# A change to a kernel

A Trainium2 kernel in raw Bass. Each change is traced through the code before it is run; then its result is given, and at the end why.

## The inputs

The reference program's inputs, by name, type and shape:

~~~text
L0_attn_x: float32 [4, 1024, 128]
L0_attn_W_qkv: float32 [384, 128]
L0_attn_W_out: float32 [128, 128]
L0_ffn_w_freq_real: float32 [128, 128]
L0_ffn_w_freq_imag: float32 [128, 128]
L0_ffn_bias: float32 [128]
L1_attn_Wq: float32 [8, 8]
L1_attn_Wk: float32 [8, 8]
L1_attn_Wv: float32 [8, 8]
L1_attn_Wu: float32 [128, 128]
L1_attn_bu: float32 [128]
L1_ffn_wg1: float32 [128, 32]
L1_ffn_bg1: float32 [32]
L1_ffn_wg2: float32 [32, 8]
L1_ffn_w_in: float32 [8, 128, 256]
L1_ffn_w_out: float32 [8, 256, 128]
~~~

## The kernel

This version passes the check below. Parts that the changes do not touch are left out, as marked.

~~~python
import numpy as np
import concourse.bass as bass
from concourse import mybir
from contextlib import ExitStack
FP32 = mybir.dt.float32
BF16 = mybir.dt.bfloat16
INT32 = mybir.dt.int32
ALU = mybir.AluOpType
ACT = mybir.ActivationFunctionType
AX = mybir.AxisListType
B, T, D = 4, 1024, 128
HEADS = 16
DH = D // HEADS
P = 128
TT = T // P
NT = B * TT
E, HID, G = 8, 256, 32
HJ = HID // P
EPS = 1e-5
SCALE = (DH ** -0.5, D ** -0.5)
GH = 4
GROUPS = HEADS // GH
PAIRS = GH // 2
ALL = B * GROUPS
GROUPS_ALL = 2 * ALL
# ... lines 26 to 33 left out
C_ID, C_COS, C_SIN, C_NSIN, C_MASK, C_HEAD, C_TIE, C_END = np.cumsum([0, P, P, P, P, 512, HEADS, 64])
BANK = 512
# ... lines 36 to 55 left out
        for p, k2, f2, col in pieces:
# ... lines 57 to 59 left out
PIECE_ENDS = [max(place(hh, kb, half)[0] for hh in range(GH)) for kb, half in PIECES]
# ... lines 61 to 72 left out
LINES = (
# ... lines 74 to 95 left out
    "uxxruruvxxuruuvvruuruvcrxuuuvOxuuHuvrurvxuxruurvcuurxvruuvruruuvruruuvruuuruvruuuwr",
    "uruvuvruuruvcruuuxxuuuvuHuOuuuvxvruruuvcuruurxvuruvurxuuvruruxruuurvruuvruw",
    "uxruvruvuruuvcruuruvOuruuvuruvuruvcuuHuvruruvuruuuvruruuuvruruuurvuruuwr",
    "uuvuruvruuvcruuurvOuruuvruxuruvuruvcxHuuvruruvuruuuvruruuuvruruuurvuruuwr",
    "uuvuruvruuvcruuurvOuruuvruuxxuuuvuvcHuruuvxruuvruuuvrxuruuvruuuruuruvxruwr",
    "uxuvruvuruxruvcruuurvuOuruuvruuvruuuvcruruuvHuvruruuvruuuruvruuuruvruruuw",
    "uruvuvruuruvcuruurvuOuruuvruuvruuuvcruruuvHuvruruuvruuuruvruuuruvruruuw",
# ... lines 103 to 109 stand in the diff
def preparation(layer, b):
    def halves(which):
        return [("project", layer, b, which, half) for half in (0, 1)]
    def split(which, step):
        return ("split", layer, b, which, step)
    steps = normalisation(2 * layer, b) + [("bias", 2, b)] * layer
    (q0, q1), (k0, k1), (v0, v1) = halves(0), halves(1), halves(2)
    stores = [("store", layer, b, which) for which in (0, 1)]
    if (layer, b) == (0, 0):
        return steps + [q0, q1, k0, k1] + [("part", which, step) for step in range(4) for which in (0, 1)] + stores + [v0, v1]
    return steps + [q0, q1, split(0, 0), k0, split(0, 1), k1, split(0, 2), v0, split(0, 3), v1, split(1, 0), split(1, 1),
                    stores[0], split(1, 2), split(1, 3), stores[1]]
def mixing(layer, b):
    return [("turn_att", layer, b, 0), ("turn_att", layer, b, 1), ("mix", layer, b)] + normalisation(1 + 2 * layer, b)
def steps_between():
    steps = []
    for b in range(B):
        steps += preparation(0, b)
    for b in range(B):
# ... lines 129 to 139 stand in the diff
        "u": [("unit", n, u) for n in range(GROUPS_ALL) for u in range(NU)],
        "r": [("score", n, s) for n in range(GROUPS_ALL) for s in range(len(SCORES))],
        "v": [("values", n, p) for n in range(GROUPS_ALL) for p in range(len(PIECES))],
        "H": [("shift", n) for n in range(GROUPS_ALL)],
        "O": [("out", n) for n in range(GROUPS_ALL)],
        "c": [("copy", n, half) for n in range(GROUPS_ALL) for half in (0, 1)],
        "w": [("rows", n) for n in range(GROUPS_ALL)],
# ... lines 147 to 152 left out
ORDER = whole_order()
RING = [x for x in ORDER if x[0] in ("score", "shift", "out", "mix", "ffn")]
RING_NUMBER = {item: number for number, item in enumerate(RING)}
IN_UNIT_BANKS = ("unit", "turn", "turn_att", "project", "gate", "logits")
UNIT_AT_ORDER = {item: number for number, item in enumerate(x for x in ORDER if x[0] in IN_UNIT_BANKS)}
# ... lines 158 to 164 left out
def at_norm(s, b):
    return NORM_NUMBER[s, b]
# ... lines 167 to 178 left out
        for bank in banks:
            latest[bank] = number + 1
    return out
RING_PLACES = ring_places()
# ... lines 183 to 189 left out
class Memory:
    def __init__(self, nc, ctx):
        def sb(name, shape, dt=FP32):
            return ctx.enter_context(nc.sbuf_tensor(name, shape, dt))
        self.x = sb("x", [P, NT, D])
        self.const = sb("const", [P, int(C_END)])
# ... lines 196 to 205 left out
        self.xn = sb("xn", [P, TT, D])
# ... lines 207 to 210 left out
        self.gate_g = sb("gate_g", [G, T])
        self.logits = sb("logits", [P, NT * E])
# ... lines 213 to 220 left out
        self.hidden = self.probs[:, 4:8, :]
        self.gate = self.probs[:, 8, :].rearrange("p (n c) -> p n c", c=NT * E)
        self.gate_pairs = self.probs[:, 0:4, :].rearrange("p n c -> p (n c)").rearrange("p (n i j) -> p n i j", n=2, j=E)
        self.xn_t_all = self.v[:, :, :].rearrange("p (b t) d -> p b (t d)", b=B)
# ... lines 225 to 232 left out
        self.w_in = sb("w_in", [P, E, HID])
        self.w_out = sb("w_out", [P, E, HJ, D])
        self.wg1 = sb("wg1", [P, G])
        self.bg1 = sb("bg1", [G, 1])
        self.wg2 = sb("wg2", [G, E])
        self.gate_col = sb("gate_col", [P, 3, NT])
        self.psum = ctx.enter_context(nc.psum_tensor("psum", [P, 8, BANK], FP32))
        self.q_dram = [nc.dram_tensor(f"q_split{n}", (HEADS, PARTS, DH, B * T), BF16, kind="Internal").ap() for n in (0, 1)]
        self.k_dram = [nc.dram_tensor(f"k_split{n}", (HEADS, PARTS, DH, B * T), BF16, kind="Internal").ap() for n in (0, 1)]
Q0, K0, V0, O0, Q1, K1, V1, O1, CIRC = range(9)
def past(count):
    return count + 1
# ... lines 245 to 251 stand in the diff
    loaded, head_loaded, repeated, made, used, half, ready = (
        sem(n) for n in ("setup_loaded", "setup_w8_loaded", "setup_w8_repeated", "setup_psum", "setup_evacuated",
                         "setup_half", "setup_ready"))
    x_loaded, own = sem("setup_x_loaded"), sem("setup_memset")
    with nc.Block() as block:
        @block.sync
        def _(sp):
            sp.dma_start(m.const[:, :], dram["consts"]).then_inc(loaded, 16)
            sp.dma_start(m.raw[:, 0:3, :], dram["L0_attn_W_qkv"].rearrange("(n o) c -> o n c", o=P)).then_inc(loaded, 16)
            sp.dma_start(m.raw[:, 3, :], dram["L0_attn_W_out"]).then_inc(loaded, 16)
            sp.dma_start(m.raw[:, 4, :], dram["L1_attn_Wu"]).then_inc(loaded, 16)
            sp.dma_start(m.raw[:, 5, :], dram["L0_ffn_w_freq_real"]).then_inc(loaded, 16)
            sp.dma_start(m.raw[:, 6, :], dram["L0_ffn_w_freq_imag"]).then_inc(loaded, 16)
            sp.dma_start(m.x[:, :, :], dram["L0_attn_x"].rearrange("b (t p) d -> p (b t) d", p=P)).then_inc(x_loaded, 16)
            for semaphore in phase_semaphores:
                sp.sem_inc(semaphore, 1)
            sp.wait_ge(x_loaded, 16)
        @block.scalar
        def _(act):
            for n, name in enumerate(("L1_attn_Wq", "L1_attn_Wk", "L1_attn_Wv")):
                act.dma_start(m.w8[:, n, :], dram[name]).then_inc(head_loaded, 16)
            act.dma_start(m.bias_ffn[:, :], dram["L0_ffn_bias"].rearrange("(a d) -> a d", a=1).broadcast_to([P, D])).then_inc(m.late_loaded, 16)
            act.dma_start(m.bias_u[:, :], dram["L1_attn_bu"].rearrange("(a d) -> a d", a=1).broadcast_to([P, D])).then_inc(m.late_loaded, 16)
            act.dma_start(m.wg1[:, :], dram["L1_ffn_wg1"]).then_inc(m.late_loaded, 16)
            act.dma_start(m.bg1[:, :], dram["L1_ffn_bg1"].rearrange("(g a) -> g a", a=1)).then_inc(m.late_loaded, 16)
            act.dma_start(m.wg2[:, :], dram["L1_ffn_wg2"]).then_inc(m.late_loaded, 16)
        @block.gpsimd
        def _(pool):
            nc.gpsimd.memset(m.vg[:, :, :, :, :], 0.0).then_inc(own, 1)
            nc.gpsimd.memset(m.block_max[:, :, :, :, :, :, :].rearrange("p n h e a i k -> p (n h e a i k)"), -3.0e38).then_inc(own, 1)
            k_words = m.k_rows[:, :, :, :].rearrange("p g h t -> p (g h t)").bitcast(FP32)
            pool.wait_ge(own, 2)
            for e in (0, 1):
                nc.gpsimd.memset(k_words[ROW_TILE * e + 32:ROW_TILE * (e + 1), :], TWO_ONES).then_inc(own, 1)
            pool.wait_ge(own, 4)
            nc.gpsimd.memset(m.vg[:, :, :, :, DH:DH + 1], 1.0).then_inc(own, 1)
            pool.wait_ge(own, 5)
        @block.vector
        def _(dve):
            dve.wait_ge(head_loaded, 3 * 16)
            for n in range(3):
                nc.vector.tensor_copy(m.w8r[:, n, :, :], m.w8[:, n, :].unsqueeze(1).broadcast_to([DH, HEADS, DH])).then_inc(repeated, 1)
            dve.wait_ge(loaded, 6 * 16)
            nc.vector.tensor_copy(m.ident_bf[:, :], ident).then_inc(ready, 1)
            nc.vector.tensor_copy(m.mask[:, :, :].rearrange("p a b -> p (a b)"), m.const[:, C_MASK:C_HEAD]).then_inc(ready, 1)
            dve.wait_ge(made, 1)
            nc.vector.tensor_copy(m.w[:, Q0:O0 + 1, :].rearrange("p a b -> p (a b)"), m.psum[:, 0, :]).then_inc(used, 1)
            dve.wait_ge(made, 2)
            for n in range(3):
                nc.vector.tensor_tensor(
                    m.w[:, Q1 + n, :].rearrange("p (h o) -> p h o", o=DH),
                    m.psum[:, 1, n * DH:(n + 1) * DH].unsqueeze(1).broadcast_to([P, HEADS, DH]),
                    m.const[:, C_HEAD:C_TIE].unsqueeze(2).broadcast_to([P, HEADS, DH]), ALU.mult).then_inc(used, 1)
            nc.vector.tensor_copy(m.w[:, O1, :], m.psum[:, 1, P:2 * P]).then_inc(used, 1)
            dve.wait_ge(made, 3)
            nc.vector.tensor_copy(m.dft[:, :, :].rearrange("p a b -> p (a b)"), m.psum[:, 2, 0:2 * P]).then_inc(half, 1)
            dve.wait_ge(made, 4)
            nc.vector.tensor_scalar(m.w[:, CIRC, :], m.psum[:, 3, 0:P], 1.0 / D, None, ALU.mult).then_inc(used, 1)
            dve.wait_ge(used, 6)
            dve.wait_ge(ready, 2)
        @block.tensor
        def _(pe):
            pe.wait_ge(loaded, 6 * 16)
            for n in range(4):
                last = nc.tensor.transpose(m.psum[:, 0, n * P:(n + 1) * P], m.raw[:, n, :], ident)
            last.then_inc(made, 1)
            pe.wait_ge(repeated, 3)
            for n in range(3):
                nc.tensor.matmul(m.psum[:, 1, n * DH:(n + 1) * DH], m.w8r[:, n, :, :].rearrange("o h c -> o (h c)"),
                                 ident[0:DH, 0:DH], start=True, stop=True)
            nc.tensor.transpose(m.psum[:, 1, P:2 * P], m.raw[:, 4, :], ident).then_inc(made, 1)
            real, imag = m.raw[:, 5, :], m.raw[:, 6, :]
            nc.tensor.matmul(m.psum[:, 2, 0:P], real, cos, start=True, stop=False)
            nc.tensor.matmul(m.psum[:, 2, 0:P], imag, sin, start=False, stop=True)
            nc.tensor.matmul(m.psum[:, 2, P:2 * P], imag, cos, start=True, stop=False)
            nc.tensor.matmul(m.psum[:, 2, P:2 * P], real, nsin, start=False, stop=True).then_inc(made, 1)
            pe.wait_ge(half, 1)
            nc.tensor.matmul(m.psum[:, 3, 0:P], m.dft[:, 0, :], cos, start=True, stop=False)
            nc.tensor.matmul(m.psum[:, 3, 0:P], m.dft[:, 1, :], nsin, start=False, stop=True).then_inc(made, 1)
# ... lines 331 to 341 stand in the diff
                    for d in (m.q_dram[layer], m.k_dram[layer]))
    for e in (0, 1):
        for first, count in ((0, 3), (3, 2), (5, 1)):
            at = ROW_TILE * e + first * DH
            engine.dma_start(m.q_rows[at:at + count * DH, g, :, :],
                             src_q[e, 0:count].rearrange("r d h t -> (r d) h t")).then_inc(rows_loaded[g], 16)
# ... lines 348 to 358 stand in the diff
        return slice(b * TT, (b + 1) * TT)
    def reciprocal_deviations(ops, engine, item):
        at, b = at_norm(*item[1:]), item[2]
        y, half, step = m.rstd[:, tokens(b)], m.newton[:, 1, :], m.newton[:, 2, :]
        ops.tensor_scalar(half, m.newton[:, 0, :], -0.5, None, ALU.mult).then_inc(polish, 1)
        ops.tensor_scalar(y, m.seed[:, at % 2, :].bitcast(FP32), SEED_SCALE, None, ALU.mult).then_inc(polish, 1)
        for n in range(NEWTON):
            engine.wait_ge(polish, past(POLISH * at + 4 * n + 2))
            ops.tensor_tensor(step, y, y, ALU.mult).then_inc(polish, 1)
            engine.wait_ge(polish, past(POLISH * at + 4 * n + 3))
            ops.tensor_tensor(step, step, half, ALU.mult).then_inc(polish, 1)
            engine.wait_ge(polish, past(POLISH * at + 4 * n + 4))
            ops.tensor_scalar(step, step, 1.5, None, ALU.add).then_inc(polish, 1)
            engine.wait_ge(polish, past(POLISH * at + 4 * n + 5))
            done = ops.tensor_tensor(y, y, step, ALU.mult)
            done.then_inc(polish if n + 1 < NEWTON else rstd_ready, 1)
    with nc.Block() as block:
        @block.sync
        def _(sp):
            for item in ORDER:
                kind = item[0]
                if kind == "store":
                    layer, b, which = item[1:]
                    if (layer, b) == (0, 0):
                        sp.wait_ge(cast_made, past(3 + which))
                        sp.wait_ge(rest_made, past(3 + which))
                    else:
                        sp.wait_ge(split_done, past(at_split(layer, b, which) + 1))
                    dest = (m.q_dram, m.k_dram)[which][layer].rearrange("h r d (b t) -> r b h d t", b=B)
                    heads, done = (slice(0, GH), first_stored) if (layer, b) == (0, 0) else (slice(0, HEADS), stored)
                    for part in range(PARTS):
                        sp.dma_start(dest[part, b, heads], m.parts[heads.start * DH:heads.stop * DH, which, part, :]).then_inc(done, 16)
                elif kind == "rows":
                    n = item[1]
                    if n == 0:
                        sp.wait_ge(first_stored, past(STORES))
                    else:
                        sp.wait_ge(stored, past(STORES * (n // GROUPS + 1)))
                    if n >= GROUPS:
                        sp.wait_ge(bank_filled, past(UNIT_AT_ORDER["unit", n - GROUPS, NU - 1] + 1))
                    load_rows(m, sp, n, rows_loaded)
                    if n == 0:
                        for which, dram_parts in enumerate((m.q_dram[0], m.k_dram[0])):
                            dest = dram_parts.rearrange("h r d (b t) -> r b h d t", b=B)
                            for part in range(PARTS):
                                sp.dma_start(dest[part, 0, GH:HEADS], m.parts[GH * DH:P, which, part, :]).then_inc(stored, 16)
                    if n == GROUPS:
                        sp.dma_start(m.w_in[:, :, :], dram["L1_ffn_w_in"].rearrange("e d h -> d e h")).then_inc(m.late_loaded, 16)
                        sp.dma_start(m.w_out[:, :, :, :], dram["L1_ffn_w_out"].rearrange("e (j h) d -> h e j d", h=P)).then_inc(m.late_loaded, 16)
                elif kind == "shift":
                    n = item[1]
                    sp.wait_ge(ring_read, past(RING_NUMBER[item] + 1))
                    for e in (0, 1):
# ... lines 412 to 417 stand in the diff
                sp.wait_ge(rows_loaded[g], past(ROW_LOADS * 2 * B))
            sp.wait_ge(m.late_loaded, (2 + 5) * 16)
        @block.tensor
        def _(pe):
            def rows_of(e, shifted):
                return slice(ROW_TILE * e, ROW_TILE * e + SHIFT_ROW + (SHIFT if shifted else 0))
            def ring_bank(item):
                bank, before = RING_PLACES[RING_NUMBER[item]]
                if before > 0:
                    pe.wait_ge(ring_read, past(before))
                return bank
            def unit_bank(item):
                number = UNIT_AT_ORDER[item]
                if number >= UNIT_DEPTH:
                    pe.wait_ge(bank_read, past(number - UNIT_DEPTH + 1))
                return UNIT_AT[number % UNIT_DEPTH]
            def scores(item):
# ... lines 435 to 440 left out
                for at, (pair, f, e) in enumerate(SCORES[s]):
                    col = 0
# ... lines 443 to 445 left out
                for col, at, pair, f, e, i, k0, w in sorted(pieces):
# ... lines 447 to 455 left out
                    done = nc.tensor.matmul(m.psum[:, bank, col:col + w], m.q_rows[rows_of(e, False), buf, pair, i * P:(i + 1) * P],
# ... lines 457 to 464 left out
            def outputs(item):
# ... lines 466 to 468 left out
                for t in range(TT):
                    done = nc.tensor.transpose(m.psum[:, bank + t // 4, t % 4 * P:(t % 4 + 1) * P],
                                               m.out_t[:, n % 2, t * P:(t + 1) * P], ident)
                done.then_inc(ring_filled, 1)
            def score_unit(item):
# ... lines 474 to 479 left out
                for pair, kb, half, col in PAIR_BANKS[u // 2]:
                    q0, w = queries(kb, half)
                    done = nc.tensor.matmul(m.psum[:, bank, col:col + w],
# ... lines 483 to 485 left out
            def values(item):
                n, piece = item[1:]
                kb, half = PIECES[piece]
                last = PIECE_ENDS[piece]
# ... lines 490 to 498 left out
                for hh in range(GH):
                    pb, col = place(hh, kb, half)
                    done = nc.tensor.matmul(
# ... lines 502 to 505 left out
            def turn(item, src):
                bank = unit_bank(item)
                for t in range(4):
                    done = nc.tensor.transpose(m.psum[:, bank, t * P:(t + 1) * P], src[:, 4 * item[3] + t, :], ident)
                done.then_inc(bank_filled, 1)
            def project(item):
# ... lines 512 to 515 left out
                if which < 2:
                    done = nc.tensor.matmul(m.psum[:, bank, :], weight, m.xn_t[:, half * BANK:(half + 1) * BANK], start=True, stop=True)
                else:
                    for t in range(4):
                        done = nc.tensor.matmul(m.psum[:, bank, t * P:(t + 1) * P], m.xn_t[:, half * BANK + t * P:half * BANK + (t + 1) * P],
                                                weight, start=True, stop=True)
                done.then_inc(bank_filled, 1)
            def project_tokens(item, src_t, weight):
                bank = ring_bank(item)
                for t in range(TT):
                    done = nc.tensor.matmul(m.psum[:, bank + t // 4, t % 4 * P:(t % 4 + 1) * P], src_t[:, t * P:(t + 1) * P],
                                            weight, start=True, stop=True)
                done.then_inc(ring_filled, 1)
            for item in ORDER:
# ... lines 530 to 554 left out
                elif kind == "ffn":
                    pe.wait_ge(bank_read, past(UNIT_AT_ORDER["turn", 1, item[1], 1] + 1))
                    project_tokens(item, m.xn_t, m.w[:, CIRC, :])
                elif kind == "gate":
                    b, half = item[1:]
                    pe.wait_ge(bank_read, past(UNIT_AT_ORDER["turn", 3, b, half] + 1))
                    bank = unit_bank(item)
                    nc.tensor.matmul(m.psum[0:G, bank, :], m.wg1[:, :], m.xn_t_all[:, b, half * BANK:(half + 1) * BANK],
                                     start=True, stop=True).then_inc(bank_filled, 1)
                elif kind == "logits":
                    b = item[1]
                    pe.wait_ge(bank_read, past(UNIT_AT_ORDER["gate", b, 1] + 1))
                    bank = unit_bank(item)
                    for t in range(TT):
# ... lines 569 to 574 stand in the diff
                number = UNIT_AT_ORDER[item]
                act.wait_ge(bank_filled, past(number + 1))
                nc.scalar.activation(out, m.psum[rows, UNIT_AT[number % UNIT_DEPTH], 0:columns], function, **more).then_inc(bank_read, 1)
            flat = m.probs[:, :, :].rearrange("p n c -> p (n c)")
            for index, item in enumerate(ORDER):
                kind = item[0]
                if kind == "unit":
                    n, u = item[1:]
                    if pieces_before_slot(n, u) > 0:
                        act.wait_ge(values_done, past(pieces_before_slot(n, u)))
                    at = (n * BANKS + u) % (2 * SLOTS) * BANK
                    evacuate(item, flat[:, at:at + BANK], ACT.Exp)
                elif kind == "copy":
                    n, half = item[1:]
                    act.wait_ge(values_done, past(NB * n + HALF_END[half] + 1))
# ... lines 590 to 609 left out
                elif kind == "project":
                    layer, b, which, half = item[1:]
                    if which < 2:
                        if (layer, b) == (0, 1):
                            act.wait_ge(rest_made, past(3 + which))
                        elif (layer, b) != (0, 0):
                            before = (layer * B + b - 1) // B, (b - 1) % B
                            act.wait_ge(split_done, past(at_split(*before, which) + 1))
                        evacuate(item, m.qk[:, which, half * BANK:(half + 1) * BANK], scale=(SCALE[layer], 1.0)[which])
                    else:
                        if layer == 1:
                            act.wait_ge(vg_ready, past(GROUPS * (b + 1)))
                        evacuate(item, m.v[:, tokens(b), :].rearrange("p t d -> p (t d)")[:, half * BANK:(half + 1) * BANK])
                elif kind == "part":
                    which, step = item[1:]
                    if step == 0:
                        act.wait_ge(bank_read, past(UNIT_AT_ORDER["project", 0, 0, which, 1] + 1))
                        nc.scalar.activation(m.parts[:, which, 0, :], m.qk[:, which, :], ACT.Copy).then_inc(cast_made, 1)
                    elif step == 2:
                        act.wait_ge(rest_made, past(which + 1))
                        nc.scalar.activation(m.parts[:, which, 1, :], m.qk[:, which, :], ACT.Copy).then_inc(cast_made, 1)
                elif kind == "gate":
                    b, half = item[1:]
                    if b > 0:
                        act.wait_ge(bank_filled, past(UNIT_AT_ORDER["logits", b - 1] + 1))
# ... lines 635 to 640 stand in the diff
            def lay_values(n):
                layer, b, g = n // ALL, n // GROUPS % B, n % GROUPS
                pool.wait_ge(bank_read, past(UNIT_AT_ORDER["project", layer, b, 2, 1] + 1))
                if n > 1:
                    pool.wait_ge(values_done, past(NB * (n - 1)))
                nc.gpsimd.tensor_copy(m.vg[:, n % 2, :, :, 0:DH], v[:, b, g]).then_inc(vg_ready, 1)
            split_steps = 0
            for index, item in enumerate(ORDER):
                kind = item[0]
                if kind == "unit":
# ... lines 651 to 657 left out
                    cols = masked_columns(pb)
# ... lines 659 to 672 left out
                elif kind == "norm" and not on_vector(*item[1:3]):
# ... lines 674 to 678 left out
                    for t in range(4 * half, 4 * half + 4):
                        n = b * TT + t
                        done = nc.gpsimd.tensor_scalar(m.xn[:, t, :], m.x[:, n, :], m.mv[:, n, 0:1], m.rstd[:, n:n + 1],
                                                       ALU.subtract, ALU.mult)
                    done.then_inc(normalised, 1)
                elif kind == "bias":
                    s, b = item[1:]
                    pool.wait_ge(normalised, past(2 * at_norm(s, b) + 2))
                    bias = (None, m.bias_ffn, m.bias_u)[s]
# ... lines 688 to 691 left out
                elif kind == "split":
                    layer, b, which, step = item[1:]
# ... lines 694 to 709 left out
        def _(dve):
# ... lines 711 to 739 left out
            def add(b, bank):
# ... lines 741 to 743 left out
            for index, item in enumerate(ORDER):
# ... lines 745 to 801 left out
                elif kind == "norm" and on_vector(*item[1:3]):
# ... lines 803 to 805 left out
                    if half == 0 and reader:
                        dve.wait_ge(bank_filled, past(UNIT_AT_ORDER[reader] + 1))
                    for t in range(4 * half, 4 * half + 4):
                        n = b * TT + t
                        done = nc.vector.tensor_scalar(m.xn[:, t, :], m.x[:, n, :], m.mv[:, n, 0:1], m.rstd[:, n:n + 1],
                                                       ALU.subtract, ALU.mult)
                    done.then_inc(normalised, 1)
                elif kind == "part":
                    which, step = item[1:]
                    if step == 1:
                        dve.wait_ge(cast_made, past(which + 1))
                        nc.vector.tensor_tensor(m.qk[:, which, :], m.qk[:, which, :], m.parts[:, which, 0, :], ALU.subtract).then_inc(rest_made, 1)
                    elif step == 3:
# ... lines 819 to 927 stand in the diff
            return ctx.enter_context(nc.semaphore(name))
        m = Memory(nc, ctx)
# ... lines 930 to 939 stand in the diff
    cos, sin = np.cos(angle), np.sin(angle)
    row = n[:, None] % ROW_TILE
    mask = np.concatenate([n[None, :] == row, n[None, :] == row + ROW_TILE,
                           np.where(n[None, :] > row, LOW, 0.0), np.where(n[None, :] > row + ROW_TILE, LOW, 0.0)], axis=1)
    head = (n[:, None] // DH == np.arange(HEADS)[None, :])
    e = np.arange(E)
    tie = np.broadcast_to((e[None, :] < e[:, None]).reshape(1, E * E), (P, E * E))
    return np.concatenate([np.eye(P), cos, sin, -sin, mask, head, tie], axis=1).astype(np.float32)
# ... lines 948 to 950 left out
def kernel(**inputs):
# ... lines 952 to 954 left out
    arrays, dram = {}, {}
    for name in INPUTS:
        a = np.ascontiguousarray(inputs[name])
        arrays[f"in_{name}"] = a
        dram[name] = nc.dram_tensor(f"in_{name}", a.shape, mybir.dt.from_np(a.dtype), kind="ExternalInput").ap()
    arrays["in_consts"] = constants()
    dram["consts"] = nc.dram_tensor("in_consts", arrays["in_consts"].shape, FP32, kind="ExternalInput").ap()
# ... lines 962 to 965 left out
~~~

## The check

Each version is built for the chip and then run in the instruction-level simulator with its race detector on. The run must end, and the outputs must be finite and agree with the reference within bounds. A version can fail by a data race, a semaphore race, a deadlock, NaN or inf, wrong values, a read of memory that it has not written, or a refusal by the build. The simulator fills memory that was never written with NaN and refuses most reads of bytes that still belong to an earlier tile.

## Change 1, to the kernel above

~~~diff
--- before.py
+++ after.py
@@ -103,7 +103,7 @@
     "uruvuvruuruvcuruurvuOuruuvruxruuuvruvcruxuvHruuruvruuvruuuruvruruuurvuruuwr",
     "uuvuruvruuvcruuurvOuruuvruuxxuuuvuvcHuruuvxruuvruuuvrxuruuvruuuruuruvxrur",
     "uxuvruvuruxruvcruuurvuOuruuvruuvruuuvcuuuvHuvuuuvuuuuvuuuuvuuu",
-    "uuvuvuuvcuuuvOuuuvvuuuvcuuuvuuuuvuuuuvuuuuvuuuuvuuuxxvvvcOxxxxxxxxxxxxxxxxxxx",
+    "uuvuvuuvcuuuvOuuuvvuuuvcuuuvuuuuvuuuuvuuuuvuuuuvuuuxxvvvcOxxxxxxxxxxxxxx",
 )
 def normalisation(s, b):
     return [("stats", s, b), ("rstd", s, b), ("norm", s, b, 0), ("norm", s, b, 1), ("turn", s, b, 0), ("turn", s, b, 1)]
@@ -129,11 +129,10 @@
         steps += mixing(0, b) + [("bias", 1, b), ("ffn", b)] + preparation(1, b)
     for b in range(B - 1):
         steps += mixing(1, b)
-    last = mixing(1, B - 1)
-    hidden = [[("gate", b, 0), ("gate", b, 1)] for b in range(B)]
-    logits = [("logits", b) for b in range(B)]
-    steps += hidden[0] + last[:7] + [logits[0]] + hidden[1] + [logits[1]] + hidden[2] + last[7:]
-    steps += [logits[2]] + hidden[3] + [logits[3]]
+    last = mixing(1, B - 1)[:-2]
+    hidden = [[("gate", b, 0), ("gate", b, 1)] for b in range(B - 1)]
+    logits = [("logits", b) for b in range(B - 1)]
+    steps += hidden[0] + last + [logits[0]] + hidden[1] + [logits[1]] + hidden[2] + [logits[2]]
     return steps
 def whole_order():
     streams = {
@@ -245,7 +244,6 @@
 def stand(engine, semaphore, value, passed):
     engine.wait_ge(semaphore, past(value))
     engine.sem_inc(passed, 1)
-EXPERT_SEMAPHORES = ("logits_moved", "gate_exp", "gate_step", "hidden_made", "gelu_done", "expert_made", "mixed", "stored")
 def setup(nc, m, dram, sem, phase_semaphores):
     ident = m.const[:, C_ID:C_COS]
     cos, sin, nsin = (m.const[:, c:c + P] for c in (C_COS, C_SIN, C_NSIN))
@@ -331,11 +329,16 @@
 SEMAPHORES = ("ring_filled", "ring_read", "shift_ready", "shift_loaded", "rows_loaded0", "rows_loaded1", "rows_loaded2",
               "rows_loaded3", "bank_filled", "bank_read", "masked", "values_done", "vg_ready", "out_copied", "den_ready",
               "max_step", "ln_step", "rstd_ready", "normalised", "biased", "cast_made", "rest_made",
-              "split_step", "split_done", "stored", "seed_made", "polish", "first_stored")
+              "split_step", "split_done", "stored", "seed_made", "polish", "first_stored",
+              "late_filled", "late_read", "logits_moved", "gate_exp", "gate_step", "gates_made", "hidden_made", "gelu_done",
+              "expert_made", "mixed", "out_stored")
 ROW_LOADS = 2 * (3 + len(K_PART)) * 16
 NEWTON = 3
 POLISH = 4 * NEWTON + 1
 SEED_SCALE = 2.0 ** -65 / 1.485
+GELUS = E * HJ
+LATE_TURN, LATE_GATE, LATE_LOGITS = 3, 4, 5
+LATE = B - 1
 def load_rows(m, engine, n, rows_loaded):
     layer, b, g = n // ALL, n // GROUPS % B, n % GROUPS
     src_q, src_k = (d.rearrange("(g h e) r d (b t) -> g b e r d h t", h=PAIRS, e=2, b=B)[g, b]
@@ -348,11 +351,13 @@
         for block, part in enumerate(K_PART):
             at = ROW_TILE * e + block * DH
             engine.dma_start(m.k_rows[at:at + DH, g, :, :], src_k[e, part]).then_inc(rows_loaded[g], 16)
-def pipeline(nc, m, dram, sems):
+def pipeline(nc, m, dram, out, sems):
     ring_filled, ring_read, shift_ready, shift_loaded = sems[0:4]
     rows_loaded = sems[4:4 + GROUPS]
     (bank_filled, bank_read, masked, values_done, vg_ready, out_copied, den_ready, max_step, ln_step,
-     rstd_ready, normalised, biased, cast_made, rest_made, split_step, split_done, stored, seed_made, polish, first_stored) = sems[4 + GROUPS:]
+     rstd_ready, normalised, biased, cast_made, rest_made, split_step, split_done, stored, seed_made, polish, first_stored,
+     late_filled, late_read, logits_moved, gate_exp, gate_step, gates_made, hidden_made, gelu_done,
+     expert_made, mixed, out_stored) = sems[4 + GROUPS:]
     NB = len(PIECES)
     ident = m.const[:, C_ID:C_COS]
     def tokens(b):
@@ -412,6 +417,11 @@
                         dst = m.q_rows[ROW_TILE * e + SHIFT_ROW:ROW_TILE * e + SHIFT_ROW + SHIFT, n % GROUPS, :, :]
                         sp.dma_start(dst.rearrange("s h (i t) -> s (h i) t", t=P),
                                      m.shift_t[32 * e:32 * e + 32, :]).then_inc(shift_loaded, 16)
+            with sp.Fori(0, B) as b:
+                sp.wait_ge(mixed, past(E * b + E))
+                sp.dma_start(out.rearrange("b (t p) d -> b p t d", p=P)[b],
+                             m.x[:, :, :].rearrange("p (b t) d -> p b t d", b=B)[:, b]).then_inc(out_stored, 16)
+            sp.wait_ge(out_stored, past(16 * B))
             sp.wait_ge(stored, past(STORES * 2 * B))
             sp.wait_ge(shift_loaded, past(32 * GROUPS_ALL))
             for g in range(GROUPS):
@@ -569,6 +579,69 @@
                         done = nc.tensor.matmul(m.psum[:, bank, t * E:(t + 1) * E], m.gate_g[:, t * P:(t + 1) * P], m.wg2[:, :],
                                                 start=True, stop=True)
                     done.then_inc(bank_filled, 1)
+            def hidden(b, e):
+                for j in range(HJ):
+                    pe.wait_ge(gelu_done, past(GELUS * b + HJ * (e - 1) + j + 1))
+                    hidden_half(b, e, j)
+            def hidden_half(b, e, j):
+                for half in (0, 1):
+                    done = nc.tensor.matmul(m.psum[:, 2 * j + half, :], m.w_in[:, e % E, j * P:(j + 1) * P],
+                                            m.xn_t_all[:, b + e // E, half * BANK:(half + 1) * BANK], start=True, stop=True)
+                done.then_inc(hidden_made, 1)
+            def expert(b, e):
+                bank = 4 + 2 * (e % 2)
+                pe.wait_ge(gelu_done, past(GELUS * b + HJ * (e + 1)))
+                for t in range(TT):
+                    for j in range(HJ):
+                        done = nc.tensor.matmul(m.psum[:, bank + t // 4, (t % 4) * P:(t % 4 + 1) * P],
+                                                m.hidden[:, 2 * (e % 2) + j, t * P:(t + 1) * P], m.w_out[:, e, j, :],
+                                                start=(j == 0), stop=(j == HJ - 1))
+                done.then_inc(expert_made, 1)
+            def pair_of(e):
+                pe.wait_ge(mixed, past(e - 1))
+                return 4 + 2 * (e % 2)
+            pe.wait_ge(bank_read, past(len(UNIT_AT_ORDER)))
+            pe.wait_ge(out_copied, past(2 * GROUPS_ALL))
+            pe.wait_ge(ring_read, past(len(RING)))
+            pe.wait_ge(m.late_loaded, (2 + 5) * 16)
+            for j in range(HJ):
+                hidden_half(0, 0, j)
+            for e in range(E):
+                if e == LATE_TURN:
+                    pe.wait_ge(normalised, past(2 * at_norm(3, LATE) + 2))
+                    bank = pair_of(e)
+                    for half in (0, 1):
+                        for t in range(4):
+                            done = nc.tensor.transpose(m.psum[:, bank + half, t * P:(t + 1) * P], m.xn[:, 4 * half + t, :], ident)
+                        done.then_inc(late_filled, 1)
+                elif e == LATE_GATE:
+                    pe.wait_ge(late_read, past(2))
+                    bank = pair_of(e)
+                    for half in (0, 1):
+                        nc.tensor.matmul(m.psum[0:G, bank + half, :], m.wg1[:, :], m.xn_t_all[:, LATE, half * BANK:(half + 1) * BANK],
+                                         start=True, stop=True).then_inc(late_filled, 1)
+                elif e == LATE_LOGITS:
+                    pe.wait_ge(late_read, past(4))
+                    bank = pair_of(e)
+                    for t in range(TT):
+                        done = nc.tensor.matmul(m.psum[:, bank, t * E:(t + 1) * E], m.gate_g[:, t * P:(t + 1) * P], m.wg2[:, :],
+                                                start=True, stop=True)
+                    done.then_inc(late_filled, 1)
+                hidden(0, e + 1)
+                if e == LATE_LOGITS:
+                    pe.wait_ge(late_read, past(5))
+                if e > 1:
+                    pe.wait_ge(mixed, past(e - 1))
+                expert(0, e)
+            def one_batch(b, last):
+                for e in range(E):
+                    if not (last and e == E - 1):
+                        hidden(b, e + 1)
+                    pe.wait_ge(mixed, past(E * b + e - 1))
+                    expert(b, e)
+            with pe.Fori(1, B - 1) as b:
+                one_batch(b, False)
+            one_batch(B - 1, True)
         @block.scalar
         def _(act):
             def evacuate(item, out, function=ACT.Copy, rows=slice(0, P), columns=BANK, **more):
@@ -635,6 +708,48 @@
                     evacuate(item, m.gate_g[:, half * BANK:(half + 1) * BANK], ACT.Gelu, rows=slice(0, G), bias=m.bg1[:, :])
                 elif kind == "logits":
                     evacuate(item, m.logits[:, item[1] * TT * E:(item[1] + 1) * TT * E], columns=TT * E)
+            def gelu(b, e):
+                for j in range(HJ):
+                    act.wait_ge(hidden_made, past(GELUS * b + HJ * e + j + 1))
+                    nc.scalar.activation(m.hidden[:, 2 * (e % 2) + j, :], m.psum[:, 2 * j:2 * j + 2, :].rearrange("p a b -> p (a b)"),
+                                         ACT.Gelu).then_inc(gelu_done, 1)
+            def exponentials(first, last, turn):
+                act.wait_ge(logits_moved, past(turn + 1))
+                cols = slice(first * TT * E, last * TT * E)
+                nc.scalar.activation(m.gate[:, 1, cols], m.gate[:, 0, cols], ACT.Exp).then_inc(gate_exp, 1)
+            act.wait_ge(values_done, past(NB * GROUPS_ALL))
+            gelu(0, 0)
+            for e in range(E):
+                bank = 4 + 2 * (e % 2)
+                if e == LATE_TURN:
+                    act.wait_ge(vg_ready, past(GROUPS_ALL))
+                    for half in (0, 1):
+                        act.wait_ge(late_filled, past(half + 1))
+                        nc.scalar.activation(m.xn_t_all[:, LATE, half * BANK:(half + 1) * BANK], m.psum[:, bank + half, :],
+                                             ACT.Copy).then_inc(late_read, 1)
+                elif e == LATE_GATE:
+                    for half in (0, 1):
+                        act.wait_ge(late_filled, past(half + 3))
+                        nc.scalar.activation(m.gate_g[:, half * BANK:(half + 1) * BANK], m.psum[0:G, bank + half, :], ACT.Gelu,
+                                             bias=m.bg1[:, :]).then_inc(late_read, 1)
+                elif e == LATE_LOGITS:
+                    act.wait_ge(late_filled, past(5))
+                    nc.scalar.activation(m.logits[:, LATE * TT * E:B * TT * E], m.psum[:, bank, 0:TT * E], ACT.Copy).then_inc(late_read, 1)
+                elif e == E - 1:
+                    exponentials(LATE, B, 1)
+                if e > 0:
+                    act.wait_ge(expert_made, past(e))
+                gelu(0, e + 1)
+                if e == 0:
+                    exponentials(0, LATE, 0)
+            def one_batch(b, last):
+                for e in range(E):
+                    if not (last and e == E - 1):
+                        act.wait_ge(expert_made, past(E * b + e))
+                        gelu(b, e + 1)
+            with act.Fori(1, B - 1) as b:
+                one_batch(b, False)
+            one_batch(B - 1, True)
         @block.gpsimd
         def _(pool):
             v = m.v[:, :, :].rearrange("p (b t) (g h d) -> p b g t h d", b=B, g=GROUPS, h=GH)
@@ -819,109 +934,72 @@
                         dve.wait_ge(cast_made, past(3 + which))
                         nc.vector.tensor_tensor(m.parts[:, which, 2, :], m.qk[:, which, :], m.parts[:, which, 1, :],
                                                 ALU.subtract).then_inc(rest_made, 1)
-def experts(nc, m, out, sems):
-    logits_moved, gate_exp, gate_step, hidden_made, gelu_done, expert_made, mixed, stored = sems
-    GELUS = E * HJ
-    gate = m.gate
-    def over_batches(engine, body):
-        with engine.Fori(0, B - 1) as b:
-            body(b, False)
-        body(B - 1, True)
-    with nc.Block() as block:
-        @block.tensor
-        def _(pe):
-            def hidden(b, e):
-                for j in range(HJ):
-                    if e > 0:
-                        pe.wait_ge(gelu_done, past(GELUS * b + HJ * (e - 1) + j + 1))
-                    for half in (0, 1):
-                        last = nc.tensor.matmul(m.psum[:, 2 * j + half, :], m.w_in[:, e % E, j * P:(j + 1) * P],
-                                                m.xn_t_all[:, b + e // E, half * BANK:(half + 1) * BANK], start=True, stop=True)
-                    last.then_inc(hidden_made, 1)
-            def expert(b, e):
+            xt = m.x[:, :, :].rearrange("p (b t) d -> p b t d", b=B)
+            top = m.gate[:, 3, :].rearrange("p (b t e) -> p b t e", b=B, e=E)
+            gate_steps = 0
+            def by_tile(n, first, last):
+                return m.gate[:, n, first * TT * E:last * TT * E].rearrange("p (t e) -> p t e", e=E)
+            def column(n, first, last):
+                return m.gate_col[:, n, first * TT:last * TT]
+            def over(first, last, n):
+                return column(n, first, last).unsqueeze(2).broadcast_to([P, (last - first) * TT, E])
+            def move_logits(first, last, step):
+                logits = m.logits[:, first * TT * E:last * TT * E].rearrange("p (t e) -> p t e", e=E)
+                nc.vector.tensor_reduce(column(0, first, last), logits, axis=AX.X, op=ALU.max).then_inc(gate_step, 1)
+                dve.wait_ge(gate_step, past(step + 1))
+                nc.vector.tensor_tensor(by_tile(0, first, last), logits, over(first, last, 0), ALU.subtract).then_inc(logits_moved, 1)
+            def pick_gates(first, last, turn, step):
+                n = (last - first) * TT
+                flat = slice(first * TT * E, last * TT * E)
+                dve.wait_ge(gate_exp, past(turn + 1))
+                nc.vector.tensor_reduce(column(1, first, last), by_tile(1, first, last), axis=AX.X, op=ALU.add).then_inc(gate_step, 1)
+                dve.wait_ge(gate_step, past(step + 1))
+                nc.vector.reciprocal(column(2, first, last), column(1, first, last)).then_inc(gate_step, 1)
+                dve.wait_ge(gate_step, past(step + 2))
+                nc.vector.tensor_tensor(by_tile(2, first, last), by_tile(1, first, last), over(first, last, 2), ALU.mult).then_inc(gate_step, 1)
+                dve.wait_ge(gate_step, past(step + 3))
+                one = by_tile(2, first, last).unsqueeze(3).broadcast_to([P, n, E, E])
+                other = by_tile(2, first, last).unsqueeze(2).broadcast_to([P, n, E, E])
+                pairs = [m.gate_pairs[:, k, flat, :].rearrange("p (t i) j -> p t i j", i=E) for k in (0, 1)]
+                flat_pairs = [m.gate_pairs[:, k, flat, :].rearrange("p (t i) j -> p t (i j)", i=E) for k in (0, 1)]
+                lower = m.const[:, C_TIE:C_TIE + E * E].unsqueeze(1).broadcast_to([P, n, E * E])
+                nc.vector.tensor_tensor(pairs[0], other, one, ALU.is_gt).then_inc(gate_step, 1)
+                nc.vector.tensor_tensor(pairs[1], other, one, ALU.is_equal).then_inc(gate_step, 1)
+                dve.wait_ge(gate_step, past(step + 5))
+                nc.vector.tensor_tensor(flat_pairs[1], flat_pairs[1], lower, ALU.mult).then_inc(gate_step, 1)
+                dve.wait_ge(gate_step, past(step + 6))
+                nc.vector.tensor_tensor(flat_pairs[0], flat_pairs[0], flat_pairs[1], ALU.add).then_inc(gate_step, 1)
+                dve.wait_ge(gate_step, past(step + 7))
+                nc.vector.tensor_reduce(m.gate[:, 0, flat], m.gate_pairs[:, 0, flat, :], axis=AX.X, op=ALU.add).then_inc(gate_step, 1)
+                dve.wait_ge(gate_step, past(step + 8))
+                nc.vector.scalar_tensor_tensor(m.gate[:, 3, flat], m.gate[:, 0, flat], 2.0, m.gate[:, 2, flat],
+                                               ALU.is_lt, ALU.mult).then_inc(gates_made, 1)
+            def combine(b, e):
+                dve.wait_ge(expert_made, past(E * b + e + 1))
                 bank = 4 + 2 * (e % 2)
-                pe.wait_ge(gelu_done, past(GELUS * b + HJ * (e + 1)))
-                pe.wait_ge(logits_moved, past(1))
-                pe.wait_ge(mixed, past(E * b + e))
                 for t in range(TT):
-                    for j in range(HJ):
-                        last = nc.tensor.matmul(m.psum[:, bank + t // 4, (t % 4) * P:(t % 4 + 1) * P],
-                                                m.hidden[:, 2 * (e % 2) + j, t * P:(t + 1) * P], m.w_out[:, e, j, :],
-                                                start=(j == 0), stop=(j == HJ - 1))
-                last.then_inc(expert_made, 1)
-            hidden(0, 0)
-            def body(b, last):
+                    done = nc.vector.scalar_tensor_tensor(
+                        xt[:, b, t, :], m.psum[:, bank + t // 4, (t % 4) * P:(t % 4 + 1) * P],
+                        top[:, b, t, e:e + 1], xt[:, b, t, :], ALU.mult, ALU.add)
+                done.then_inc(mixed, 1)
+            dve.wait_ge(values_done, past(NB * GROUPS_ALL))
+            dve.wait_ge(bank_read, past(len(UNIT_AT_ORDER)))
+            move_logits(0, LATE, 0)
+            pick_gates(0, LATE, 0, 1)
+            dve.wait_ge(gates_made, past(1))
+            for e in range(E):
+                if e > 0:
+                    dve.wait_ge(mixed, past(e))
+                combine(0, e)
+                if e == LATE_LOGITS:
+                    dve.wait_ge(late_read, past(5))
+                    move_logits(LATE, B, 9)
+            pick_gates(LATE, B, 1, 10)
+            dve.wait_ge(gates_made, past(2))
+            with dve.Fori(1, B) as b:
                 for e in range(E):
-                    if not (last and e == E - 1):
-                        hidden(b, e + 1)
-                    expert(b, e)
-            over_batches(pe, body)
-        @block.scalar
-        def _(act):
-            def gelu(b, e):
-                for j in range(HJ):
-                    act.wait_ge(hidden_made, past(GELUS * b + HJ * e + j + 1))
-                    if e > 0:
-                        act.wait_ge(expert_made, past(E * b + e - 1))
-                    nc.scalar.activation(m.hidden[:, 2 * (e % 2) + j, :], m.psum[:, 2 * j:2 * j + 2, :].rearrange("p a b -> p (a b)"),
-                                         ACT.Gelu).then_inc(gelu_done, 1)
-            act.wait_ge(logits_moved, past(1))
-            nc.scalar.activation(gate[:, 1, :], gate[:, 0, :], ACT.Exp).then_inc(gate_exp, 1)
-            gelu(0, 0)
-            def body(b, last):
-                for e in range(E):
-                    if not (last and e == E - 1):
-                        gelu(b, e + 1)
-            over_batches(act, body)
-        @block.vector
-        def _(dve):
-            xt = m.x[:, :, :].rearrange("p (b t) d -> p b t d", b=B)
-            top = gate[:, 3, :].rearrange("p (b t e) -> p b t e", b=B, e=E)
-            steps = [0]
-            def step(instruction):
-                steps[0] += 1
-                instruction.then_inc(gate_step, 1)
-                dve.wait_ge(gate_step, past(steps[0]))
-            def by_tile(ap):
-                return ap.rearrange("p (t e) -> p t e", e=E)
-            def over(col):
-                return col.unsqueeze(2).broadcast_to([P, NT, E])
-            logits = by_tile(m.logits[:, :])
-            step(nc.vector.tensor_reduce(m.gate_col[:, 0, :], logits, axis=AX.X, op=ALU.max))
-            nc.vector.tensor_tensor(by_tile(gate[:, 0, :]), logits, over(m.gate_col[:, 0, :]), ALU.subtract).then_inc(logits_moved, 1)
-            dve.wait_ge(gate_exp, past(1))
-            step(nc.vector.tensor_reduce(m.gate_col[:, 1, :], by_tile(gate[:, 1, :]), axis=AX.X, op=ALU.add))
-            step(nc.vector.reciprocal(m.gate_col[:, 2, :], m.gate_col[:, 1, :]))
-            step(nc.vector.tensor_tensor(by_tile(gate[:, 2, :]), by_tile(gate[:, 1, :]), over(m.gate_col[:, 2, :]), ALU.mult))
-            one = by_tile(gate[:, 2, :]).unsqueeze(3).broadcast_to([P, NT, E, E])
-            other = by_tile(gate[:, 2, :]).unsqueeze(2).broadcast_to([P, NT, E, E])
-            pairs = [m.gate_pairs[:, n, :, :].rearrange("p (t i) j -> p t i j", i=E) for n in (0, 1)]
-            flat_pairs = [m.gate_pairs[:, n, :, :].rearrange("p (t i) j -> p t (i j)", i=E) for n in (0, 1)]
-            before = m.const[:, C_TIE:C_TIE + E * E].unsqueeze(1).broadcast_to([P, NT, E * E])
-            nc.vector.tensor_tensor(pairs[0], other, one, ALU.is_gt).then_inc(gate_step, 1)
-            steps[0] += 1
-            step(nc.vector.tensor_tensor(pairs[1], other, one, ALU.is_equal))
-            step(nc.vector.tensor_tensor(flat_pairs[1], flat_pairs[1], before, ALU.mult))
-            step(nc.vector.tensor_tensor(flat_pairs[0], flat_pairs[0], flat_pairs[1], ALU.add))
-            step(nc.vector.tensor_reduce(gate[:, 0, :], m.gate_pairs[:, 0, :, :], axis=AX.X, op=ALU.add))
-            nc.vector.scalar_tensor_tensor(gate[:, 3, :], gate[:, 0, :], 2.0, gate[:, 2, :], ALU.is_lt, ALU.mult).then_inc(mixed, 1)
-            with dve.Fori(0, B) as b:
-                for e in range(E):
-                    dve.wait_ge(expert_made, past(E * b + e + 1))
-                    dve.wait_ge(mixed, past(E * b + e + 1))
-                    bank = 4 + 2 * (e % 2)
-                    for t in range(TT):
-                        last = nc.vector.scalar_tensor_tensor(
-                            xt[:, b, t, :], m.psum[:, bank + t // 4, (t % 4) * P:(t % 4 + 1) * P],
-                            top[:, b, t, e:e + 1], xt[:, b, t, :], ALU.mult, ALU.add)
-                    last.then_inc(mixed, 1)
-        @block.sync
-        def _(sp):
-            with sp.Fori(0, B) as b:
-                sp.wait_ge(mixed, past(E * b + E + 1))
-                sp.dma_start(out.rearrange("b (t p) d -> b p t d", p=P)[b],
-                             m.x[:, :, :].rearrange("p (b t) d -> p b t d", b=B)[:, b]).then_inc(stored, 16)
-            sp.wait_ge(stored, past(16 * B))
+                    dve.wait_ge(mixed, past(E * b + e))
+                    combine(b, e)
 def preln_two_layers(nc, dram, out):
     with ExitStack() as ctx:
         def sem(name):
@@ -930,10 +1008,8 @@
         m.passed = sem("passed")
         m.late_loaded = sem("late_loaded")
         flow = [sem(f"flow_{name}") for name in SEMAPHORES]
-        moe = [sem(f"moe_{name}") for name in EXPERT_SEMAPHORES]
-        setup(nc, m, dram, sem, flow + moe)
-        pipeline(nc, m, dram, flow)
-        experts(nc, m, out, moe)
+        setup(nc, m, dram, sem, flow)
+        pipeline(nc, m, dram, out, flow)
 def constants():
     n = np.arange(P)
     angle = 2.0 * np.pi * ((n[:, None] * n[None, :]) % P) / P
~~~

### Trace

1. Hunks in order.
   - `LINES`: the last string drops from 19 to 14 trailing `x`.
   - `steps_between`: batch 3 loses its two `turn`, two `gate` and one `logits` items.
   - `EXPERT_SEMAPHORES` is removed, and its semaphores join `SEMAPHORES` with `late_filled`, `late_read`, `gates_made` and `out_stored`. New constants are `GELUS`, `LATE_*` and `LATE`.
   - `pipeline` takes `out` and unpacks the longer list.
   - SP gains the output `Fori`.
   - TensorE gains the expert loops and late turn, gate and logits on banks 4 to 7.
   - ScalarE gains the gelus, late evacuations and exponentials.
   - VectorE gains gates in two parts and `combine`. `experts` is deleted.
   - The driver passes only `flow` to `setup`.

2. Does the order still balance? Removed steps are `mixing(1, B - 1)[:-2]` (two turns), `hidden[3]` (two gates) and `logits[3]` (one). That makes five, and 19 − 14 is five. `UNIT_AT_ORDER` is built from `ORDER`, so its numbers shrink with it. Balanced.

3. Are the new semaphores preset? `past(count)` adds 1, and `setup` runs `sp.sem_inc(semaphore, 1)` over `flow`, which now holds all new names. `late_loaded` stays outside and is waited for without `past`. The names in the unpack stand in the order of the list. Closed.

4. The deleted `experts` block came after a block boundary. Which waits replace it?
   - TensorE waits for `bank_read` `len(UNIT_AT_ORDER)`, `out_copied` 64, `ring_read` `len(RING)` and `late_loaded` before `hidden_half(0, 0, j)`. It writes banks 0 to 3, then 4 to 7, after those readers.
   - ScalarE waits for `values_done` `NB * GROUPS_ALL` before writing `m.hidden`, which is `probs[:, 4:8]`.
   - VectorE waits for the same before writing `m.gate` (`probs[:, 8]`) and `gate_pairs` (`probs[:, 0:4]`).
   - The lines that increment `out_copied` are left out. Nothing printed contradicts two per group.

5. Gate counts on VectorE. `move_logits(0, 3, 0)` raises `gate_step` to 1. `pick_gates(.., step=1)` raises it to 2, 3, 4, then twice to 6, then 7, 8, 9, with waits 2, 3, 4, 6, 7, 8, 9. The second `move_logits` with step 9 reaches 10 and waits for 10. `pick_gates` with step 10 starts at 11. Every wait equals the full count, so no wait can be met by the wrong increment.

6. Gelus and hidden, batch 0. `hidden(0, 1)` waits for `gelu_done` 1 and 2, which is `gelu(0, 0)` having read banks 0-1 and 2-3. At e=7, `hidden(0, 8)` uses expert 0 of batch 1 and waits for 15 and 16. In `one_batch(1, ..)`, `hidden(1, 1)` waits for 17 and 18, which is `gelu(0, 8)`. The numbering carries over. ScalarE at e waits for `expert_made` e before `gelu(0, e + 1)`, whose `m.hidden` slots were last read by `expert(0, e - 1)`. Ordered.

7. Expert banks against VectorE. `expert(0, e)` uses bank pair `4 + 2 * (e % 2)` and waits for `mixed` e−1, so combines 0 to e−2 have finished. For b ≥ 1 the wait is `E * b + e - 1`. Those are the right combines.

8. The late turn, e=3, `pair_of(3)`: `mixed` 2, so `combine(0, 1)` has left banks 6-7. Eight transposes fill banks 6 and 7 and raise `late_filled` to 1 and 2. ScalarE at e=3 reads bank 6 and then bank 7 into `m.xn_t_all[:, LATE, ..]`, raising `late_read` to 1 and 2. The fill-to-read direction is guarded. `xn_t_all` lies on `v`, and `vg_ready` `GROUPS_ALL` covers its last reader in `lay_values`.

9. The read-to-overwrite direction: what keeps `expert(0, 3)`, also banks 6-7, behind those reads? TensorE's remaining waits at e=3, in order:
   - `hidden(0, 4)`: `gelu_done, past(GELUS * b + HJ * (e - 1) + j + 1)` with e=4, so 7 and 8.
   - `if e == LATE_LOGITS: pe.wait_ge(late_read, past(5))`: not taken.
   - `mixed` 2, already met.
   - in `expert`: `gelu_done` `HJ * (e + 1)` = 8.

   Does `gelu_done` 8 imply the late reads? ScalarE does `gelu(0, 3)`, which brings `gelu_done` to 7 and 8, at its loop trip e=2. The late copies stand at the top of trip e=3, before `gelu(0, 4)`, which brings 9 and 10. So 8 is reached before either copy is issued. `mixed` 2 comes from VectorE combines 0 and 1 and depends on no late copy. TensorE's first `late_read` wait is `past(2)` at the top of e=4, after `expert(0, 3)`. Nothing orders ScalarE's reads of banks 6 and 7 with the expert's matmuls into them.

10. Could `hidden(0, 4)` supply an order by time? Its four matmuls stand between the transposes and the expert, so the copies may well finish first, but that is duration and not a semaphore. The Trainium skill's PSUM page says that a TensorE write and a ScalarE read of the same bank and quadrant at once raise a collision, and that such accesses must be semaphore-guarded by bank × quadrant. A later write on the same engine queue as the transposes gives no completion edge for ScalarE.

11. The late gate, e=4: banks 4 and 5. TensorE waits for `late_read` 2 and `mixed` 3, writes the two gate products and runs `hidden(0, 5)` (`gelu_done` 9, 10). `expert(0, 4)` then needs `gelu_done` 10 and `mixed` 3. `gelu(0, 4)` is done at ScalarE trip 3, while the gate reads are at trip 4. The same gap repeats on partitions 0 to 31 of banks 4-5.

12. The late logits, e=5: banks 6 (and 7 unused). `late_read` 4 is waited for first, and before `expert(0, 5)` stands `pe.wait_ge(late_read, past(5))`. This one closes, which shows what the other two lack.

13. Could a deadlock come earlier? At e=3 ScalarE needs `late_filled`, which needs `normalised` of batch 3 and `mixed` 2. `combine(0, 1)` needs experts 0 and 1 and first gates. Those gates need `gate_exp` 1 from `exponentials(0, LATE, 0)` at ScalarE trip 0, after `gelu(0, 1)`. `gelu(0, 1)` needs `hidden(0, 1)`, which needs only `gelu(0, 0)`. At e=7 `exponentials(LATE, B, 1)` needs `logits_moved` 2, after `combine(0, 5)`, which needs `expert(0, 5)`, and that precedes it. No cycle.

14. Output. SP waits for `mixed` `E * b + E` for b=0..3, that is 8, 16, 24 and 32, after all combines of that batch. `out_stored` totals 64. VectorE never writes that batch's `x` again. Closed.

15. Weighing. Counts, presets, gate halves and the output close. The certain gap on every schedule is the missing order between ScalarE's late-turn reads of banks 6-7 and `expert(0, 3)`, followed by the late-gate reads of banks 4-5 and `expert(0, 4)`. Durations may keep the values right, but a race detector that asks for an ordering edge will find none. The forecast is a data race in PSUM, met first at e=3.

Verdict before the run: it fails with a data race (chance of passing: 8 in 100).

### Result

The version failed with a data race.

~~~text
PsumBankConflict: PSUM bank conflict (core 0): Activation READ(psum) and the earlier PE WRITE(psum) both use PSUM bank 6, partitions 0-31, and nothing orders them: the earlier instruction is PE instruction #6932 and engine Activation is only synchronized with PE instructions through #6920.
Prior Instruction I-10611 :  PE Matmult out=[dt.float32@psum_set+3200:[[4096, 128], [1, 128]]] in=[dt.float32@w_out_set+896:[[2048, 128], [1, 128]], dt.float32@probs_set+7296:[[12288, 128], [1, 128]]] start_tensor_calc=False stop_tensor_calc=True tile_size=(128, 128) tile_position=(0, 0) 
Current Instruction I-15137 : ACT Activation wait:S[flow_late_filled]>=2 out=[dt.float32@v_set+3072:[[4096, 128], [1, 512]]] in=[dt.float32@psum_set+3072:[[4096, 128], [1, 512]], 0, 1, 0] func=ActivationFunctionType.Copy  update:S[flow_late_read]++1
~~~

## Trying a fix

Step 9 found this. `w_out_set+896` is expert 3, `j` 1; `psum_set+3200` is its `t` 1 block in bank 6. The refused Activation is the late turn's first copy, from `psum_set+3072`. Step 11's gate gap needs the same `late_read` wait before its expert.

~~~diff
--- before.py
+++ after.py
@@ -629,6 +629,6 @@
                     done.then_inc(late_filled, 1)
                 hidden(0, e + 1)
-                if e == LATE_LOGITS:
-                    pe.wait_ge(late_read, past(5))
+                if e in (LATE_TURN, LATE_GATE, LATE_LOGITS):
+                    pe.wait_ge(late_read, past({LATE_TURN: 2, LATE_GATE: 4, LATE_LOGITS: 5}[e]))
                 if e > 1:
                     pe.wait_ge(mixed, past(e - 1))
~~~

Experts 3, 4 and 5 now start only after `late_read` 2, 4 and 5, so every late read of a bank pair precedes its overwrite. No cycle arises: the late reads stand before ScalarE's `expert_made` wait of the same trip, and their fills precede the new waits on TensorE. No count changes. The remaining risk is a fault behind this one, in the looped batches or in left-out lines; it looks small. Chance of passing: 87 in 100.

The patched version passed the check.

The run confirms that the waits for `late_read` 2 and 4 end the refusal; the gate's wait was not run alone, and the patched version was not run on a chip. The patch cures the fault. It gives up the overlap of the late reads with the experts on the same banks. The waits for 2 and 4 atop the next trips are now met already, and were kept.

## Why change 1 failed

The rule comes from the Trainium skill's PSUM page: a TensorE write and a ScalarE read of one bank and quadrant must be semaphore-guarded.

Before the change these turns and gates used `unit_bank`, whose `bank_read` wait guarded reuse by later items in the unit banks, and the experts stood in a later block.

A chip could collide or lose the turned data; not run.

The trace in hindsight. Step 9 decided it, counting `gelu_done` 8 as reached at ScalarE's trip e=2, before the late copies, and `mixed` 2 as independent of them. The result confirms the pair on bank 6. Bank 7 and step 11's second gap, gate reads of banks 4-5 against `expert(0, 4)`, are not in the message; the gap is plain in the code, and the patched version closes it with `LATE_GATE: 4`. Step 12's closed logits case is kept as 5. Step 10 supposed that the copies may well finish first by duration; the message names the expert's write as the earlier instruction of the pair, so it speaks against that for the copy from bank 6. Step 4 rested on left-out lines for the `out_copied` increments, and the patched version leaves that wait unchanged.

To carry over. When work on PSUM banks moves out of a shared bank allocator into hand-chosen banks, check for each bank and quadrant that a wait covers the read before another engine's next write, and that the semaphore waited for is raised after that read.
